# A change to a kernel

A Trainium2 kernel in raw Bass. Each change is traced through the code before it is run; then its result is given, and at the end why.

## The inputs

The reference program's inputs, by name, type and shape:

~~~text
L0_attn_x: float32 [4, 1024, 128]
L0_attn_W_in: float32 [256, 128]
L0_attn_W_state: float32 [128, 128]
L0_attn_W_dt: float32 [128, 128]
L0_attn_b_dt: float32 [128]
L0_attn_A_log: float32 [128]
L0_attn_W_C: float32 [128, 128]
L0_attn_D: float32 [128]
L0_attn_W_out: float32 [128, 128]
L0_ffn_gate_w: float32 [128, 8]
L0_ffn_gate_b: float32 [8]
L0_ffn_w1: float32 [8, 128, 512]
L0_ffn_b1: float32 [8, 512]
L0_ffn_w2: float32 [8, 512, 128]
L0_ffn_b2: float32 [8, 128]
L0_ffn_ln_g: float32 [128]
L0_ffn_ln_b: float32 [128]
L1_attn_xw: float32 [128]
L1_attn_rW: float32 [128, 128]
L1_attn_kW: float32 [128, 128]
L1_attn_vW: float32 [128, 128]
L1_attn_gW: float32 [128, 128]
L1_attn_r_la: float32 [64, 128]
L1_attn_r_lb: float32 [128, 64]
L1_attn_r_ll: float32 [128]
L1_attn_k_la: float32 [64, 128]
L1_attn_k_lb: float32 [128, 64]
L1_attn_k_ll: float32 [128]
L1_attn_v_la: float32 [64, 128]
L1_attn_v_lb: float32 [128, 64]
L1_attn_v_ll: float32 [128]
L1_attn_g_la: float32 [64, 128]
L1_attn_g_lb: float32 [128, 64]
L1_attn_g_ll: float32 [128]
L1_attn_d_la: float32 [64, 128]
L1_attn_d_lb: float32 [128, 64]
L1_attn_d_ll: float32 [128]
L1_attn_ln_w: float32 [8]
L1_attn_ln_b: float32 [8]
L1_attn_oW: float32 [128, 128]
L1_attn_init_state: float32 [16, 8, 8]
L1_attn_u: float32 [128]
L1_ffn_wg: float32 [8, 128]
L1_ffn_w1: float32 [8, 256, 128]
L1_ffn_w3: float32 [8, 256, 128]
L1_ffn_w2: float32 [8, 128, 256]
~~~

## The kernel

This version passes the check below. Parts that the changes do not touch are left out, as marked.

~~~python
from contextlib import ExitStack
import concourse.bass as bass
from concourse import mybir
F32 = mybir.dt.float32
F32R = mybir.dt.float32r
I32 = mybir.dt.int32
AX = mybir.AxisListType
ALU = mybir.AluOpType
ACT = mybir.ActivationFunctionType
P = 128
D = 128
NB, SEQ = 4, 1024
TOK = NB * SEQ
TILE = 512
SUB = TILE // P
NT = TOK // TILE
PAIRS = NT // 2
E = 8
FF = 512
# ... lines 20 to 22 left out
HEADS, HD = 16, 8
# ... lines 24 to 30 left out
GROUPS = TOK // P
# ... lines 32 to 48 left out
COL_WG = len(VECTORS)
COL_LNW = COL_WG + E
COL_LNB = COL_LNW + 1
COLS = COL_LNB + 1
SQUARES = ["Wu", "Wgate", "Wstate", "Wdt", "WC", "Wout", "rW", "kW", "vW", "gW", "oW"]
# ... lines 54 to 57 left out
    def __init__(self, eng, sem, before, held=None):
        self.eng, self.sem, self.before, self.held, self.n = eng, sem, before, held, 0
    def step(self, ins):
        ins.then_inc(self.sem, 1)
        self.n += 1
# ... lines 63 to 67 left out
class Layer:
# ... lines 69 to 71 left out
    def sb(self, name, shape, dt=F32):
        return self.ctx.enter_context(self.nc.sbuf_tensor(f"{self.name}_{name}", shape, dt))
# ... lines 74 to 87 left out
def clear(eng, res, slots_x, p, later):
# ... lines 89 to 91 left out
    eng.dma_start(slots_x[start * P:(start + n) * P, :].rearrange("(t p) d -> p t d", p=P),
                  res["zeros"][:, :, :].broadcast_to([P, n, D])).then_inc(later[f"slots_zeroed{p}"], 16)
def setup(nc, ins, x, res, ident, slots_x, later):
    with ExitStack() as ctx:
        L = Layer(nc, ctx, "setup")
# ... lines 97 to 102 left out
        def _(sp):
# ... lines 104 to 107 left out
            small(ident[:, :], ins["const_ident"])
            small(res["gate0"][:, :], ins["L0_ffn_gate_w"])
            small(res["gate_bias"][:, :], row(ins["L0_ffn_gate_b"]).broadcast_to([P, E]))
            small(res["before"][:, :], ins["const_before"])
            small(res["tile_start"][:, :], ins["const_tile_start"])
            small(res["post_g"][:, :], row(ins["L0_ffn_ln_g"]).broadcast_to([P, D]))
            small(res["post_b"][:, :], row(ins["L0_ffn_ln_b"]).broadcast_to([P, D]))
            sp.wait_ge(first_in, 16)
        @block.gpsimd
        def _(pool):
# ... lines 118 to 122 left out
            pool.memset(res["eps"][:, :], EPS)
# ... lines 124 to 127 left out
def first_loads(sp, ins, x, res, slots_x, later):
# ... lines 129 to 136 left out
    sp.dma_start(res["bias"][:, :], ins["L0_ffn_b2"].rearrange("(a e) f -> a (e f)", a=1).broadcast_to([P, E * D])).then_inc(later["bias_in"], 16)
QUARTERS = 4
ATTENTION_LOADS = 1 + 1 + 9 + 2 * len(LORAS) + 1 + 2 + len(VECTORS) + 1
def attention_loads(ins, res, block_diag, later):
# ... lines 141 to 155 left out
    for c, n in ((COL_LNW, "L1_attn_ln_w"), (COL_LNB, "L1_attn_ln_b")):
        load(raw_cols[c:c + 1, :].rearrange("a (h j) -> a h j", j=HD),
             ins[n].rearrange("(a b j) -> a b j", a=1, b=1).broadcast_to([1, HEADS, HD]))
# ... lines 159 to 168 left out
def attention_weights(nc, L, res, ident, block_diag, attention_in):
    raw_sq, raw_la, raw_lb = (res[n] for n in ("raw_sq", "raw_la", "raw_lb"))
    row_of_j = L.sb("row_of_j", [P, HD])
    t1, t2, t3 = (L.sb(n, [P, 1]) for n in ("t1", "t2", "t3"))
# ... lines 173 to 175 left out
    split, misc = L.sem("split"), L.sem("misc")
# ... lines 177 to 181 left out
    a_log = res["cols"][:, COL["L0_attn_A_log"]:COL["L0_attn_A_log"] + 1]
    place = lambda banks, k: banks[k // 4][0:jobs[k][3], (k % 4) * P:(k % 4) * P + jobs[k][2]]
    def transposes(pe, banks):
        assert len(jobs) <= 4 * len(banks)
        pe.wait_ge(attention_in, 16 * ATTENTION_LOADS)
        for k, (src, _dst, rows, _cols) in enumerate(jobs):
            pe.transpose(place(banks, k), src, ident[0:rows, 0:rows]).then_inc(weight_turned, 1)
    def copies(act, banks):
        for k, (_src, dst, _rows, _cols) in enumerate(jobs):
            act.wait_ge(weight_turned, min((k // 4 + 1) * 4, len(jobs)))
            act.copy(dst, place(banks, k)).then_inc(weight_copied, 1)
    def rates(act):
# ... lines 194 to 198 left out
        act.activation(t3[:, :], t2[:, :], ACT.Ln, bias=1.0).then_inc(acted, 1)
        act.wait_ge(summed, 2)
        act.activation(res["floor"][:, :], res["neg_rate"][:, :], ACT.Exp, scale=DT_MAX).then_inc(acted, 1)
    def spreads(dve):
        dve.wait_ge(attention_in, 16 * ATTENTION_LOADS)
        dve.tensor_reduce(row_of_j[:, :], ident[:, :].rearrange("p (h j) -> p j h", j=HD), AX.X, ALU.add).then_inc(split, 1)
        dve.wait_ge(split, 1)
        for j in range(HD):
            dve.tensor_scalar(res["spread"][:, j, :], block_diag[:, :], row_of_j[:, j:j + 1], None, ALU.mult)
    def negated(dve):
        dve.wait_ge(acted, 3)
        dve.scalar_tensor_tensor(t1[:, :], a_log, 0.0, t3[:, :], ALU.max, ALU.add).then_inc(summed, 1)
        dve.wait_ge(summed, 1)
        dve.tensor_scalar(res["neg_rate"][:, :], t1[:, :], RATE_EPS, -1.0, ALU.add, ALU.mult).then_inc(summed, 1)
    def head_matrices(pool):
        pool.wait_ge(attention_in, 16 * ATTENTION_LOADS)
        pool.memset(res["sel"][:, :, :], 0.0).then_inc(misc, 1)
        pool.wait_ge(misc, 1)
        for j in range(HD):
            pool.tensor_copy(res["sel"][:, j, :].rearrange("p (h j) -> p h j", j=HD)[:, :, j],
                             block_diag[:, :].rearrange("p (h j) -> p h j", j=HD)[:, :, j]).then_inc(misc, 1)
# ... lines 220 to 225 stand in the diff
    PARTITIONS = PARTS_OF[kinds]
    NPARTS = PARTS * len(kinds)
    ALL = range(NPARTS)
    STAGE = [p // PARTS for p in ALL]
    KIND = [kinds[STAGE[p]] for p in ALL]
    PART_GROUPS = [g for groups in PARTITIONS for g in groups]
    PART_TILES = [t for groups in PARTITIONS for t in tiles_of(groups)]
    GROUP0 = [sum(PART_GROUPS[STAGE[p] * PARTS:p]) for p in ALL]
    COL0 = [STAGE[p] * GROUPS + GROUP0[p] for p in ALL]
    TILE0 = [sum(PART_TILES[:p]) for p in range(NPARTS + 1)]
    SLOT0 = [TILE0[p] - TILE0[STAGE[p] * PARTS] for p in ALL]
    NTILES = TILE0[NPARTS]
    CH = {"gelu": FF // P, "swiglu": FI // P}
# ... lines 239 to 246 left out
    both, behind = len(kinds) > 1, PARTS
# ... lines 248 to 257 left out
    gate_of = {"gelu": res["gate0"][:, :], "swiglu": res["cols"][:, COL_WG:COL_WG + E]}
    base_of = {"gelu": res["e_temp"], "swiglu": res["e_one"]}
    with ExitStack() as ctx:
        L = Layer(nc, ctx, name)
        xn = L.sb("xn", [P, GROUPS, D])
        apart = res["raw_s2"][:, :, :].rearrange("p e f -> p (e f)").rearrange("p (g d) -> p g d", d=D)
        of = lambda t, first, p: t[:, first:first + PART_GROUPS[p], :]
        tokens = [of(xn, GROUP0[p], p) for p in range(PARTS)]
        if both:
            tokens += [of(apart, 0, behind), of(apart, PART_GROUPS[behind], behind + 1),
                       of(xn, 0, behind + 2), of(xn, 2 * PART_GROUPS[2], behind + 3)]
        NCOLS = len(kinds) * GROUPS
        st, mv = L.sb("st", [P, NCOLS, 6]), L.sb("mv", [P, NCOLS, 2])
        ve, rstd = L.sb("ve", [P, NCOLS]), L.sb("rstd", [P, NCOLS])
# ... lines 272 to 281 left out
        def by_part(n, shape, drawers, dt=F32, parts=ALL):
            dims = {p: [shape_of(d, p) for d in shape] for p in parts}
            size = {p: shaped_size(dims[p]) for p in parts}
            flat = {d: L.sb(f"{n}{d}", [P, max(size[p] for p in parts if drawers[p] == d)], dt) for d in sorted({drawers[p] for p in parts})}
# ... lines 286 to 305 left out
        xT = L.sb("xT", [P, XT, TILE])
        ended = L.sb("ended", [1, MOST_TILES, E])
        expert = L.sb("expert", [1, LAG + NTILES + BODY])
        packed = L.sb("packed", [1, 2, ITERS])
        words = L.sb("words", [1, ITERS], I32)
        xs = L.sb("xs", [P, 2 * BODY, D])
        pause = L.sb("pause", [P, SUB])
        xsT = [L.sb(f"xsT{k}", [P, SET, P]) for k in range(2)]
        weights = L.sb("weights", [P, BODY, WIDE if any_gelu else FF])
        hid = L.sb("hid", [P, RING, FF if any_gelu else FI])
        sil = L.sb("sil", [P, BANKS, FI]) if any_swiglu else None
        ys = [L.sb(f"ys{k}", [P, SET, D]) for k in range(2)]
        GELU_PARTS = [p for p in ALL if KIND[p] == "gelu"]
        st2, mv2, ve2, rstd2 = (kept(n, *shape, parts=GELU_PARTS) for n, shape in (("st2", (G, 6)), ("mv2", (G, 2)), ("ve2", (G,)), ("rstd2", (G,))))
        small = L.sb("back_small", [P, TOP * PART_GROUPS[0], D])
        halves = lambda t, g, first=0: [t[:, first + k * g:first + (k + 1) * g, :] for k in range(TOP)]
        beside_xn = lambda p: [t[:, 0:PART_GROUPS[p], :] for t in spare]
        back = [halves(small, PART_GROUPS[0]), beside_xn(1), halves(xn, PART_GROUPS[2]),
                halves(xn, PART_GROUPS[3], 2 * PART_GROUPS[2]) if both else halves(small, PART_GROUPS[3])]
        if both:
            back += [halves(apart, PART_GROUPS[behind]), beside_xn(behind + 1), halves(xn, PART_GROUPS[behind + 2]),
                     halves(xn, PART_GROUPS[behind + 3], 2 * PART_GROUPS[behind + 2])]
# ... lines 328 to 335 left out
        chain, held = L.sem("dve_chain"), L.sem("held")
# ... lines 337 to 350 left out
        out_ready, y_done = L.sem("out_ready"), L.sem("y_done")
# ... lines 352 to 357 left out
        shifted = L.sem("shifted")
# ... lines 359 to 361 left out
        later_weights = attention_weights(nc, L, res, ident, block_diag, begun["attention_in"]) if begun else None
# ... lines 363 to 452 left out
        def _(pe):
            def turn_tokens(p, q):
# ... lines 455 to 460 left out
                for s in range(SUB):
                    last = pe.transpose(early[p][q][:, s * P:(s + 1) * P], tokens[p][:, q * SUB + s, :], ident[:, :])
# ... lines 463 to 476 left out
            def turn_set(k, half, i, odd):
                pe.wait_ge(loaded, i * 16 + 16)
                pe.wait_ge(set_ready, k + 1)
                for j in range(SET):
                    last = pe.transpose(turn[:, j * P:(j + 1) * P], xs[:, odd * BODY + half * SET + j, :], ident[:, :])
# ... lines 482 to 491 left out
            def second_products(s, j, e, kind):
                pe.wait_ge(hid_ready, s + (1 + BANKS))
                if j % SET == 0:
                    pe.wait_ge(y_done, s + SET)
# ... lines 496 to 500 left out
                last.then_inc(out_ready, 1)
# ... lines 502 to 524 left out
            pe.sem_inc(out_ready, RING)
# ... lines 526 to 567 left out
        def _(act):
            def copy_set(k, half):
                act.wait_ge(turned, k + 1)
                act.wait_ge(h_ready, k * SET + SET)
                act.copy(xsT[half][:, :, :], turn[:, 0:SET * P].rearrange("p (j d) -> p j d", j=SET)).then_inc(set_ready, 1)
            def nonlinear(s, j, kind):
                act.wait_ge(h_ready, s + 1 + 2 * SET)
                if kind == "gelu":
                    act.wait_ge(out_ready, s + 1)
                    for c in range(CH[kind]):
                        last = act.activation(hid[:, j % RING, c * P:(c + 1) * P], hb[j][:, c * P:(c + 1) * P], ACT.Gelu,
                                              bias=weights[:, j, FF + c:FF + c + 1])
# ... lines 580 to 582 left out
            def store(k, odd, stage):
                act.wait_ge(y_done, k * SET + 3 * SET)
# ... lines 585 to 593 left out
            def copy_tokens(p, q):
# ... lines 595 to 597 left out
                act.copy(xT[:, n % XT, :], early[p][q][:, :]).then_inc(xt_copied, 1)
# ... lines 599 to 666 left out
        def _(dve):
            ch = Steps(dve, chain, 0, held)
            def stats(p):
# ... lines 670 to 681 left out
                dve.tensor_scalar(group(ve, p), mv[:, COL0[p]:COL0[p] + PART_GROUPS[p], 1], EPS, None, ALU.add).then_inc(var_ready, 1)
            def normalise(p):
                dve.wait_ge(rstd_ready, p + 1)
                for q in range(QUADS[p]):
                    for g in range(q * SUB, (q + 1) * SUB):
                        col = COL0[p] + g
                        last = dve.tensor_scalar(tokens[p][:, g, :], x[:, GROUP0[p] + g, :], mv[:, col, 0:1], rstd[:, col:col + 1], ALU.subtract, ALU.mult)
                    last.then_inc(xn_ready, 1)
            def route(p):
                dve.wait_ge(xt_used, QUAD0[p + 1] + XT)
                lg_ps = counts[p][:, 0:CW[p]].rearrange("p (g e) -> p g e", e=E)
                if KIND[p] == "gelu":
                    ch.step(dve.tensor_tensor(lg[p][:, :, :], lg_ps, res["gate_bias"][:, :].rearrange("p (a e) -> p a e", a=1)
                                              .broadcast_to([P, PART_GROUPS[p], E]), ALU.add))
# ... lines 696 to 702 left out
                dve.tensor_tensor(diff[p][:, :], top[p][:, :, 1], top[p][:, :, 0], ALU.subtract).then_inc(diff_ready, 1)
# ... lines 704 to 710 left out
                ch.step(dve.tensor_tensor(first[p][:, :, :], lg[p][:, :, :], top[p][:, :, 0:1].broadcast_to([P, PART_GROUPS[p], E]), ALU.is_equal))
            def gates(p):
                dve.wait_ge(e2_ready, p + 1)
                ch.settle()
                ch.step(dve.tensor_tensor(weight[p][:, :, :], first[p][:, :, :],
                                          e2[p][:, :].rearrange("p (s a) -> p s a", a=1).broadcast_to([P, PART_GROUPS[p], E]), ALU.max))
                ch.step(dve.tensor_scalar(diff[p][:, :], e2[p][:, :], 1.0, None, ALU.add))
                ch.settle()
                ch.step(dve.tensor_tensor(first[p][:, :, :], weight[p][:, :, :], mask[p][:, :, :], ALU.mult))
                ch.step(dve.reciprocal(den[p][:, :], diff[p][:, :]))
                ch.settle()
                ch.step(dve.tensor_tensor(gate[p][:, :, :], first[p][:, :, :],
                                          den[p][:, :].rearrange("p (s a) -> p s a", a=1).broadcast_to([P, PART_GROUPS[p], E]), ALU.mult))
                ch.settle()
                for k in range(TOP):
                    ch.step(dve.tensor_tensor(picked[p][:, k, :, :], pos[p][:, :, :],
                                              place[p][:, k, :].rearrange("p (g a) -> p g a", a=1).broadcast_to([P, PART_GROUPS[p], E]), ALU.is_equal))
                ch.settle()
                for k in range(TOP):
                    ch.step(dve.tensor_tensor(picked[p][:, k, :, :], picked[p][:, k, :, :], gate[p][:, :, :], ALU.mult))
                ch.settle()
                dve.tensor_reduce(own[p][:, :, :], picked[p][:, :, :, :], AX.X, ALU.add).then_inc(gates_ready, 1)
            def places(p):
# ... lines 734 to 766 left out
                dve.tensor_scalar(index[p][:, :, :], place[p][:, :, :], -1.0, None, ALU.add).then_inc(index_ready, 1)
# ... lines 768 to 790 left out
            def multiply(s, j):
                dve.wait_ge(sil_ready, s + (1 - TILE0[kinds.index("swiglu") * PARTS]))
                dve.wait_ge(out_ready, s + 1)
                dve.tensor_tensor(hid[:, j % RING, 0:FI], sil[:, j, :], hb[j][:, FI:2 * FI], ALU.mult).then_inc(hid_ready, 1)
            def output(k, half, kk, es, kind):
                dve.wait_ge(out_ready, k * SET + SET + RING)
                dve.wait_ge(stored[half], kk * 16 + 16)
                if kind == "gelu":
                    for n in range(SET):
                        y, o = ys[half][:, n, :], ob[half][:, n * D:(n + 1) * D]
                        dve.tensor_tensor(y, o, res["bias"][:, bass.ds(es[n] * D, D)], ALU.add).then_inc(y_done, 1)
                else:
                    dve.tensor_copy(ys[half][:, :, :], ob[half][:, 0:SET * D].rearrange("p (j d) -> p j d", j=SET)).then_inc(y_done, SET)
# ... lines 804 to 824 left out
            def combine(p, q):
# ... lines 826 to 829 left out
                for g in gs:
                    last = dve.scalar_tensor_tensor(y[0][:, g, :], y[1][:, g, :], own[p][:, 1, g:g + 1], y[0][:, g, :], ALU.mult, ALU.add)
# ... lines 832 to 834 left out
                if KIND[p] == "swiglu":
                    xt = x[:, GROUP0[p] + q * SUB:GROUP0[p] + (q + 1) * SUB, :]
                    dve.scalar_tensor_tensor(xt, y[0][:, wide, :], 0.5, xt, ALU.mult, ALU.add).then_inc(combined, 1)
            def norm(p, q):
# ... lines 839 to 851 left out
                dve.tensor_scalar(ve2[p][:, wide], mv2[p][:, wide, 1], EPS, None, ALU.add).then_inc(var2, 1)
                for g in gs:
                    last = dve.scalar_tensor_tensor(y[1][:, g, :], y[0][:, g, :], mv2[p][:, g, 0:1], res["post_g"][:, :], ALU.subtract, ALU.mult)
                ch.step(last)
            def finish(p, q):
# ... lines 857 to 862 left out
                dve.wait_ge(shifted, QUAD0[p] + q + 1)
                for g in gs:
                    xg = x[:, GROUP0[p] + g, :]
                    last = dve.scalar_tensor_tensor(xg, y[1][:, g, :], rstd2[p][:, g:g + 1], xg, ALU.mult, ALU.add)
                last.then_inc(combined, 1)
            dve.sem_inc(y_done, 2 * SET)
# ... lines 869 to 981 left out
        def _(pool):
# ... lines 983 to 988 left out
            rests, shifts = Steps(pool, rested, 0), Steps(pool, shifted, 0)
            def shift():
                xt = x[:, shifts.n * SUB:(shifts.n + 1) * SUB, :]
                shifts.step(pool.tensor_tensor(xt, xt, res["post_b"][:, :].rearrange("p (a d) -> p a d", a=1).broadcast_to([P, SUB, D]), ALU.add))
# ... lines 993 to 1119 left out
def state_space(nc, x, res, ident, swiglu_in):
    STEPS_OF_TIME = SEQ // TILE
    PAIRS = [range(b, b + 2) for b in range(0, NB, 2)]
    col = lambda n: res["cols"][:, COL[n]:COL[n] + 1]
    w = lambda n: res["sqT"][:, SQ[n], :]
    with ExitStack() as ctx:
        L = Layer(nc, ctx, "ssm")
        per_batch = lambda n, shape=(P, TILE): [L.sb(f"{n}{b}", list(shape)) for b in range(NB)]
        xn = per_batch("xn", (P, SUB, D))
# ... lines 1129 to 1134 left out
        bank_a = [L.bank(f"bank_a{b}") for b in range(NB)]
        bank_b = [L.bank(f"bank_b{b}") for b in range(NB)]
        names = ("var_ready", "rstd_ready", "xn_ready", "xt_ps", "xt_ready", "ug_ready", "u_ready", "tanh_done", "sg_done",
                 "dt_ready", "bt_ready", "abs_done", "exp_done", "ln_done", "max_done", "dt_done", "decay_done",
                 "scan_done", "y_ready", "gated", "z_ready", "out_ready", "added", "chain")
        (var_ready, rstd_ready, xn_ready, xt_ps, xt_ready, ug_ready, u_ready, tanh_done, sg_done, dt_ready, bt_ready,
         abs_done, exp_done, ln_done, max_done, dt_done, decay_done, scan_done, y_ready, gated, z_ready, out_ready,
         added, chain) = (L.sem(n) for n in names)
# ... lines 1143 to 1152 left out
        banks = bank_a + bank_b
        block = ctx.enter_context(nc.Block())
        @block.tensor
        def _(pe):
            pe.wait_ge(swiglu_in, 16 * 3 * QUARTERS)
            for n, (srcs, _dst) in enumerate(weights):
                if n >= len(banks):
                    pe.wait_ge(weights_copied, n - len(banks) + 1)
                for j, src in enumerate(srcs):
                    last = pe.transpose(banks[n % len(banks)][:, j * P:(j + 1) * P], src, ident[:, :])
                last.then_inc(weights_turned, 1)
            pe.wait_ge(weights_copied, len(weights))
            with pe.Fori(0, STEPS_OF_TIME) as k:
                c = k * NB
                for b in range(NB):
                    pe.wait_ge(xn_ready, c + b + 1)
                    for s in range(SUB):
                        last = pe.transpose(bank_a[b][:, s * P:(s + 1) * P], xn[b][:, s, :], ident[:, :])
                    last.then_inc(xt_ps, 1)
                for b in range(NB):
                    pe.wait_ge(xt_ready, c + b + 1)
                    pe.matmul(bank_a[b][:, :], w("Wu"), xT[b][:, :], start=True, stop=True)
                    pe.wait_ge(added, c + b + 1)
                    pe.matmul(bank_b[b][:, :], w("Wgate"), xT[b][:, :], start=True, stop=True).then_inc(ug_ready, 1)
                for b in range(NB):
                    pe.wait_ge(u_ready, c + b + 1)
                    pe.matmul(bank_a[b][:, :], w("Wdt"), u[b][:, :], start=True, stop=True).then_inc(dt_ready, 1)
                for b in range(NB):
                    pe.wait_ge(sg_done, c + b + 1)
                    pe.matmul(bank_b[b][:, :], w("Wstate"), u[b][:, :], start=True, stop=True).then_inc(bt_ready, 1)
                for b in range(NB):
                    pe.wait_ge(scan_done, c + b + 1)
                    pe.matmul(bank_a[b][:, :], w("WC"), h[b][:, :], start=True, stop=True).then_inc(y_ready, 1)
                for b in range(NB):
                    pe.wait_ge(z_ready, c + b + 1)
                    for s in range(SUB):
                        last = pe.matmul(bank_b[b][:, s * P:(s + 1) * P], sg[b][:, s * P:(s + 1) * P], w("Wout"), start=True, stop=True)
                    last.then_inc(out_ready, 1)
        @block.scalar
        def _(act):
            for n, (_srcs, dst) in enumerate(weights):
                act.wait_ge(weights_turned, n + 1)
                act.copy(dst, banks[n % len(banks)][:, :].rearrange("p (c d) -> p c d", d=dst.shape[-1])).then_inc(weights_copied, 1)
            for k in range(STEPS_OF_TIME):
                c = k * NB
                for b in range(NB):
                    act.wait_ge(xt_ps, c + b + 1)
                    act.copy(xT[b][:, :], bank_a[b][:, :]).then_inc(xt_ready, 1)
                for b in range(NB):
                    act.wait_ge(ug_ready, c + b + 1)
                    act.copy(u[b][:, :], bank_a[b][:, :]).then_inc(u_ready, 1)
                    act.activation(sg[b][:, :], bank_b[b][:, :], ACT.Tanh, scale=0.5).then_inc(tanh_done, 1)
                for b in range(NB):
                    act.wait_ge(dt_ready, c + b + 1)
                    act.activation(ab[b][:, :], bank_a[b][:, :], ACT.Abs, bias=col("L0_attn_b_dt")).then_inc(abs_done, 1)
# ... lines 1208 to 1210 left out
                for b in range(NB):
                    act.wait_ge(exp_done, c + b + 1)
                    act.activation(ab[b][:, :], ab[b][:, :], ACT.Ln, bias=1.0).then_inc(ln_done, 1)
# ... lines 1214 to 1216 left out
                if k + 1 < STEPS_OF_TIME:
                    for b in range(NB):
                        act.wait_ge(shift_ready, c + b + 1)
                        act.wait_ge(xt_ps, c + b + 1)
                        for s in range(SUB):
                            last = act.activation(xn[b][:, s, :], of_group(x, k + 1 + b * STEPS_OF_TIME, s), ACT.Identity,
                                                  bias=shift[b][:, s:s + 1], scale=rstd[k + 1][b][:, s:s + 1])
                        last.then_inc(xn_ready, 1)
        @block.vector
        def _(dve):
            for b in range(NB):
                last = dve.memset(carry[b][:, :], 0.0)
            last.then_inc(chain, 1)
            dve.sem_inc(added, NB)
            ch = Steps(dve, chain, 1)
            def stats(k, batches):
# ... lines 1233 to 1242 left out
                for b in batches:
                    dve.tensor_scalar(ve[k][b][:, :], mv[k][b][:, :, 1], EPS, None, ALU.add).then_inc(var_ready, 1)
            def normalise(b):
                dve.wait_ge(rstd_ready, b + 1)
                for s in range(SUB):
                    last = dve.tensor_scalar(xn[b][:, s, :], of_group(x, b * STEPS_OF_TIME, s), mv[0][b][:, s, 0:1],
                                             rstd[0][b][:, s:s + 1], ALU.subtract, ALU.mult)
# ... lines 1250 to 1253 left out
            for k in range(STEPS_OF_TIME):
                c = k * NB
                for b in range(NB):
                    dve.wait_ge(tanh_done, c + b + 1)
                    dve.scalar_tensor_tensor(sg[b][:, :], sg[b][:, :], 1.0, bank_b[b][:, :], ALU.add, ALU.mult).then_inc(sg_done, 1)
                    if k + 1 < STEPS_OF_TIME:
                        stats(k + 1, [b])
                for b in range(NB):
                    dve.wait_ge(dt_ready, c + b + 1)
                    dve.wait_ge(abs_done, c + b + 1)
                    dve.tensor_scalar(dt[b][:, :], bank_a[b][:, :], col("L0_attn_b_dt"), 0.0, ALU.add, ALU.max).then_inc(max_done, 1)
                for b in range(NB):
                    dve.wait_ge(ln_done, c + b + 1)
                    dve.wait_ge(max_done, c + b + 1)
                    dve.tensor_tensor(dt[b][:, :], dt[b][:, :], ab[b][:, :], ALU.add).then_inc(dt_done, 1)
                if k + 1 < STEPS_OF_TIME:
                    for b in range(NB):
                        dve.wait_ge(rstd_ready, (k + 1) * NB + b + 1)
                        dve.scalar_tensor_tensor(shift[b][:, :], mv[k + 1][b][:, :, 0], -1.0, rstd[k + 1][b][:, :], ALU.mult, ALU.mult)\
                            .then_inc(shift_ready, 1)
                for pair in PAIRS:
# ... lines 1275 to 1278 left out
                    for b in pair:
                        dve.wait_ge(bt_ready, c + b + 1)
                        ch.step(dve.scalar_tensor_tensor(nbt[b][:, :], dt[b][:, :], 1.0, bank_b[b][:, :], ALU.subtract, ALU.mult))
                    ch.settle()
                    for b in pair:
                        dve.tensor_tensor_scan(h[b][:, :], dt[b][:, :], nbt[b][:, :], carry[b][:, 0:1], ALU.mult, ALU.subtract)\
                            .then_inc(scan_done, 1)
                for b in range(NB):
                    dve.wait_ge(scan_done, c + b + 1)
                    ch.step(dve.tensor_copy(carry[b][:, :], h[b][:, TILE - 1:TILE]))
                for b in range(NB + 1):
                    if b < NB:
                        dve.wait_ge(y_ready, c + b + 1)
                        dve.scalar_tensor_tensor(sg[b][:, :], bank_a[b][:, :], 0.5, sg[b][:, :], ALU.mult, ALU.mult).then_inc(gated, 1)
                    if b > 0:
                        dve.wait_ge(gated, c + b)
                        dve.scalar_tensor_tensor(sg[b - 1][:, :], xT[b - 1][:, :], col("L0_attn_D"), sg[b - 1][:, :], ALU.mult, ALU.add)\
                            .then_inc(z_ready, 1)
                for b in range(NB):
                    dve.wait_ge(out_ready, c + b + 1)
                    xt = of_tile(x, k + b * STEPS_OF_TIME)
                    dve.tensor_tensor(xt, xt, bank_b[b][:, :].rearrange("p (s d) -> p s d", s=SUB), ALU.add).then_inc(added, 1)
# ... lines 1301 to 1305 left out
                    pool.tensor_tensor(rstd[k][b][:, :], ve[k][b][:, :], res["neg_half"][:, 0:SUB], ALU.pow).then_inc(rstd_ready, 1)
def receptance(nc, x, res, ident, block_diag):
    STEPS_OF_TIME = SEQ // TILE
    col = lambda n: res["cols"][:, COL[n]:COL[n] + 1]
    w = lambda n: res["sqT"][:, SQ[n], :]
    with ExitStack() as ctx:
        L = Layer(nc, ctx, "rwkv")
        per_batch = lambda n, shape=(P, TILE): [L.sb(f"{n}{b}", list(shape)) for b in range(NB)]
        xn = per_batch("xn", (P, SUB, D))
        xT = per_batch("xT", (P, TILE + 1))
        spare = lambda n: [res[n][:, :, :].rearrange("p a b -> p (a b)")[:, b * TILE:(b + 1) * TILE] for b in range(NB)]
        dx, lx = spare("raw_s1"), spare("raw_s3")
        tw = per_batch("tw", (P, 3, TILE + 1))
        q = {p: per_batch("q" + p) for p in LORAS}
# ... lines 1320 to 1325 stand in the diff
        bank_a = [L.bank(f"bank_a{b}") for b in range(NB)]
        bank_b = [L.bank(f"bank_b{b}") for b in range(NB)]
        S = {}
# ... lines 1329 to 1336 stand in the diff
        mid = lambda b: xT[b][:, 1:TILE + 1]
        T = lambda b, k: tw[b][:, k, 0:TILE]
        @block.tensor
        def _(pe):
            with pe.Fori(0, STEPS_OF_TIME) as k:
                c = k * NB
# ... lines 1343 to 1354 stand in the diff
                    pe.matmul(bank_a[b][0:LORA, :], res["laT"][:, 2, 0:LORA], lx[b][:, :], start=True, stop=True).then_inc(S["la_d"], 1)
                def expand(n, p):
                    pair, half = LA[p]
                    rows = slice(half * LORA, (half + 1) * LORA)
                    for b in range(NB):
                        if n == 0:
                            pe.wait_ge(S["tanh_d"], c + b + 1)
                        else:
                            pe.wait_ge(S["scaled"], k * (NP * NB) + (n - 1) * NB + b + 1)
                        pe.matmul(bank_a[b][:, :], res["lbT"][rows, pair, :], tw[b][rows, pair, 0:TILE], start=True, stop=True)\
                            .then_inc(S["lb_ready"], 1)
                def project(n, p):
                    for b in range(NB):
                        pe.wait_ge(S["xin_ready"], k * (NP * NB) + n * NB + b + 1)
                        if n == 0:
                            pe.wait_ge(S["tanh_vg"], c + b + 1)
                        else:
                            pe.wait_ge(S["copied"], k * (3 * NB) + (n - 1) * NB + b + 1)
                        pe.matmul(bank_b[b][:, :], w(p + "W"), q[p][b][:, :], start=True, stop=True).then_inc(S["proj_ready"], 1)
# ... lines 1374 to 1377 left out
                for b in range(NB):
                    pe.wait_ge(S["xin_ready"], k * (NP * NB) + 4 * NB + b + 1)
                    pe.matmul(bank_a[b][0:LORA, :], res["laT"][:, 2, 0:LORA], q["d"][b][:, :], start=True, stop=True).then_inc(S["la_d2"], 1)
                for b in range(NB):
                    pe.wait_ge(S["tanh_d2"], c + b + 1)
                    pe.wait_ge(S["sg_done"], c + b + 1)
                    pe.matmul(bank_b[b][:, :], res["lbT"][0:LORA, 2, :], tw[b][0:LORA, 2, 0:TILE], start=True, stop=True).then_inc(S["lb_d2"], 1)
                for b in range(NB):
                    pe.wait_ge(S["ruk_done"], c + b + 1)
                    pe.matmul(bank_a[b][:, :], block_diag[:, :], lx[b][:, :], start=True, stop=True).then_inc(S["bonus_ps"], 1)
                def values(j):
                    for b in range(NB):
                        if j == 0:
                            pe.wait_ge(S["bonus_done"], c + b + 1)
                            pe.wait_ge(S["vl_ready"], c + b + 1)
                        else:
                            pe.wait_ge(S["scan_done"], k * (HD * NB) + (j - 1) * NB + b + 1)
                        pe.matmul(bank_a[b][:, :], res["spread"][:, j, :], vh[b][:, :], start=True, stop=False)
                        pe.matmul(bank_a[b][:, :], res["spread"][:, j, :], vl[b][:, :], start=False, stop=True).then_inc(S["ve_ready"], 1)
# ... lines 1397 to 1418 stand in the diff
            for b in range(NB):
                last = act.activation(xT[b][:, TILE:TILE + 1], ident[:, 0:1], ACT.Copy, scale=0.0)
            last.then_inc(S["acts"], 1)
            act.wait_ge(S["acts"], 1)
            with act.Fori(0, STEPS_OF_TIME) as k:
                c = k * NB
                for b in range(NB):
# ... lines 1426 to 1432 stand in the diff
                    act.wait_ge(S["la_vg"], c + b + 1)
                    act.activation(T(b, 1), bank_b[b][:, :], ACT.Tanh).then_inc(S["tanh_vg"], 1)
                for b in range(NB):
                    act.wait_ge(S["la_d"], c + b + 1)
                    act.activation(tw[b][0:LORA, 2, 0:TILE], bank_a[b][0:LORA, :], ACT.Tanh).then_inc(S["tanh_d"], 1)
                for n, p in enumerate("rkv"):
                    for b in range(NB):
                        act.wait_ge(S["proj_ready"], k * (4 * NB) + n * NB + b + 1)
                        act.copy({"r": q["r"], "k": q["k"], "v": v}[p][b][:, :], bank_b[b][:, :]).then_inc(S["copied"], 1)
                for b in range(NB):
                    act.wait_ge(S["copied"], k * (3 * NB) + 2 * NB + b + 1)
                    act.copy(vh[b][:, :], v[b][:, :]).then_inc(S["vh_ready"], 1)
                for b in range(NB):
                    act.wait_ge(S["proj_ready"], k * (4 * NB) + 3 * NB + b + 1)
                    act.activation(q["g"][b][:, :], bank_b[b][:, :], ACT.Tanh, scale=0.5).then_inc(S["tanh_g"], 1)
                for b in range(NB):
                    act.wait_ge(S["la_d2"], c + b + 1)
                    act.activation(tw[b][0:LORA, 2, 0:TILE], bank_a[b][0:LORA, :], ACT.Tanh).then_inc(S["tanh_d2"], 1)
                for b in range(NB):
                    act.wait_ge(S["lb_d2"], c + b + 1)
                    act.activation(q["d"][b][:, :], bank_b[b][:, :], ACT.Exp, bias=col("L1_attn_d_ll")).then_inc(S["exp1"], 1)
                for b in range(NB):
                    act.wait_ge(S["exp1"], c + b + 1)
                    act.activation(q["d"][b][:, :], q["d"][b][:, :], ACT.Exp, scale=-1.0).then_inc(S["w_ready"], 1)
                for j in range(HD):
                    n = k * (HD * NB) + j * NB
                    for b in range(NB):
                        if j == 0 and b == 0:
                            act.wait_ge(S["carried"], k * (HD * NB) + 1)
                        if j >= 2:
                            act.wait_ge(S["m_done"], k * (HD * NB) + (j - 2) * NB + b + 1)
                        act.copy(tw[b][:, j % 2, 0:1], carry[b][:, j:j + 1]).then_inc(S["first_ready"], 1)
                    for b in range(NB):
                        act.wait_ge(S["first_ready"], n + b + 1)
# ... lines 1467 to 1477 stand in the diff
        @block.vector
        def _(dve):
            for b in range(NB):
                last = dve.tensor_copy(carry[b][:, :], res["state0"][:, :])
# ... lines 1482 to 1487 stand in the diff
                        last = dve.bn_stats(st[k][b][:, s, :], of_group(x, k + b * STEPS_OF_TIME, s))
                ch.step(last)
                ch.settle()
                for b in batches:
                    for s in range(SUB):
                        last = dve.bn_aggr(mv[k][b][:, s, :], st[k][b][:, s, :])
                ch.step(last)
                ch.settle()
                for b in batches:
                    dve.tensor_scalar(ve[k][b][:, :], mv[k][b][:, :, 1], EPS, None, ALU.add).then_inc(S["var_ready"], 1)
            def normalise(k, b):
                dve.wait_ge(S["rstd_ready"], k * NB + b + 1)
                if k:
                    dve.wait_ge(S["xt_ps"], (k - 1) * NB + b + 1)
                for s in range(SUB):
                    last = dve.tensor_scalar(xn[b][:, s, :], of_group(x, k + b * STEPS_OF_TIME, s), mv[k][b][:, s, 0:1],
                                             rstd[k][b][:, s:s + 1], ALU.subtract, ALU.mult)
# ... lines 1505 to 1508 left out
            for k in range(STEPS_OF_TIME):
                c = k * NB
                for n in range(NB + 1):
                    if n < NB:
                        dve.wait_ge(S["xt_ready"], c + n + 1)
                        dve.tensor_tensor(dx[n][:, :], xT[n][:, 0:TILE], mid(n), ALU.subtract).then_inc(S["dx_ready"], 1)
                    if n == 0:
                        continue
                    b = n - 1
                    dve.wait_ge(S["dx_ready"], c + b + 1)
                    dve.scalar_tensor_tensor(lx[b][:, :], dx[b][:, :], col("L1_attn_xw"), mid(b), ALU.mult, ALU.add).then_inc(S["lx_ready"], 1)
                def mix(n, p):
                    for b in range(NB):
                        dve.wait_ge(S["lb_ready"], k * (NP * NB) + n * NB + b + 1)
                        dve.scalar_tensor_tensor(q[p][b][:, :], bank_a[b][:, :], col(f"L1_attn_{p}_ll"), dx[b][:, :], ALU.add, ALU.mult)\
# ... lines 1524 to 1532 stand in the diff
                    dve.wait_ge(S["vh_ready"], c + b + 1)
                    dve.tensor_tensor(vl[b][:, :], v[b][:, :], vh[b][:, :].bitcast(F32), ALU.subtract).then_inc(S["vl_ready"], 1)
                for b in range(NB):
                    dve.wait_ge(S["tanh_g"], c + b + 1)
                    dve.scalar_tensor_tensor(q["g"][b][:, :], q["g"][b][:, :], 1.0, bank_b[b][:, :], ALU.add, ALU.mult).then_inc(S["sg_done"], 1)
                for b in range(NB):
                    dve.wait_ge(S["bonus_ps"], c + b + 1)
                    dve.tensor_tensor(v[b][:, :], v[b][:, :], bank_a[b][:, :], ALU.mult).then_inc(S["bonus_done"], 1)
                for j in range(HD):
                    n = k * (HD * NB) + j * NB
                    for b in range(NB):
                        dve.wait_ge(S["ve_ready"], n + b + 1)
                        dve.tensor_tensor(bank_a[b][:, :], q["k"][b][:, :], bank_a[b][:, :], ALU.mult).then_inc(S["kv_done"], 1)
                    for b in range(NB):
                        if j == 0:
                            dve.wait_ge(S["w_ready"], c + b + 1)
                            dve.wait_ge(S["carried"], k * (HD * NB) + 1)
                        if j >= 2:
                            dve.wait_ge(S["m_done"], k * (HD * NB) + (j - 2) * NB + b + 1)
                            dve.wait_ge(S["carried"], k * (HD * NB) + (j - 2) * NB + b + 2)
# ... lines 1553 to 1582 stand in the diff
                for b in range(NB):
                    pool.wait_ge(S["var_ready"], k * NB + b + 1)
                    pool.tensor_tensor(rstd[k][b][:, :], ve[k][b][:, :], res["neg_half"][:, 0:SUB], ALU.pow).then_inc(S["rstd_ready"], 1)
                for n, p in enumerate(LORAS):
                    for b in range(NB):
                        pool.wait_ge(S["scaled"], k * (NP * NB) + n * NB + b + 1)
                        pool.tensor_tensor(q[p][b][:, :], q[p][b][:, :], mid(b), ALU.add).then_inc(S["xin_ready"], 1)
                for j in range(HD):
                    n = k * (HD * NB) + j * NB
                    for b in range(NB):
                        pool.wait_ge(S["first_ready"], n + b + 1)
                        pool.wait_ge(S["scan_done"], n + b + 1)
                        if j >= 1:
                            pool.wait_ge(S["sum_done"], k * (HD * NB) + (j - 1) * NB + b + 1)
                        pool.tensor_tensor(T(b, 2), tw[b][:, j % 2, 0:TILE], q["r"][b][:, :], ALU.mult).then_inc(S["m_done"], 1)
def build(nc, ins, out, layers=6):
    with ExitStack() as ctx:
        def sb(name, shape, dt=F32):
            return ctx.enter_context(nc.sbuf_tensor(name, shape, dt))
        x = sb("x", [P, NT * SUB, D])
        ident = sb("ident", [P, P])
        block_diag = sb("block_diag", [P, P])
        res = {}
        for n, shape in (("sqT", [P, len(SQUARES), P]), ("laT", [P, 3, P]), ("lbT", [P, 3, P]),
                         ("sel", [P, HD, P]), ("head_mean", [P, P]), ("head_centre", [P, P]),
                         ("state0", [P, HD]), ("neg_rate", [P, 1]), ("floor", [P, 1]), ("eps", [P, 1]), ("neg_half", [P, MOST]),
# ... lines 1609 to 1611 left out
            res[n] = sb(n, shape)
        res["spread"] = sb("spread", [P, HD, P], F32R)
        res["cols"] = res["laT"][:, 2, LORA:LORA + COLS]
# ... lines 1615 to 1617 left out
        with ExitStack() as raw:
# ... lines 1619 to 1624 left out
            with ExitStack() as first:
                for n, shape in (("w1", [P, E, WIDE]), ("w2", [P, E * FF // P, D]), ("bias", [P, E * D])):
# ... lines 1627 to 1630 left out
                setup(nc, ins, x, res, ident, slots_x, later)
                if layers > 0:
                    mixture(nc, "gelu0", ("gelu",), x, res, ident, slots_x, slots_y, idle_first, later,
                            attention_loads(ins, res, block_diag, later), block_diag,
                            start=lambda sp: first_loads(sp, ins, x, res, slots_x, later))
                if layers > 1:
                    state_space(nc, x, res, ident, later["swiglu_in"])
                raw_only.close()
                if layers > 2:
                    mixture(nc, "gelu1", ("gelu", "swiglu"), x, res, ident, slots_x, slots_y, idle)
            if layers > 4:
                receptance(nc, x, res, ident, block_diag)
            if layers > 5:
                mixture(nc, "swiglu1", ("swiglu",), x, res, ident, slots_x, slots_y, idle, out=out)
# ... lines 1645 to 1651 left out
def kernel(**inputs):
# ... lines 1653 to 1660 left out
    given["const_block"] = _np.kron(_np.eye(HEADS, dtype=_np.float32), _np.ones((HD, HD), _np.float32))
# ... lines 1662 to 1671 left out
~~~

## The check

Each version is built for the chip and then run in the instruction-level simulator with its race detector on. The run must end, and the outputs must be finite and agree with the reference within bounds. A version can fail by a data race, a semaphore race, a deadlock, NaN or inf, wrong values, a read of memory that it has not written, or a refusal by the build. The simulator fills memory that was never written with NaN and refuses most reads of bytes that still belong to an earlier tile. The race detector takes semaphore waits and drains, with what follows from them, as order. Queue order serves between TensorE's matmuls and transposes, except in the row-tile case below; on another engine it does not order a compute instruction's write after an earlier compute instruction's read, whatever the distance. It also counts as data races, when nothing orders them, two engines on one PSUM bank and 32-partition quadrant, reads included; two matmuls from different row tiles of one tiling mode into one bank and quadrant; and two Pool instructions in which different Q7 cores both read or both write the same 16 partitions, the cores being counted from each operand's start partition. A wait on an engine's compute instruction covers its earlier compute instructions. Most reads of SBUF or PSUM bytes last written under another tensor's name are refused, padding included.

## Change 1, to the kernel above

~~~diff
--- before.py
+++ after.py
@@ -220,6 +220,8 @@
         pool.tensor_scalar_mul(res["head_mean"][:, :], block_diag[:, :], 1.0 / HD).then_inc(misc, 1)
         pool.wait_ge(misc, 2 + HD)
         pool.tensor_tensor(res["head_centre"][:, :], ident[:, :], res["head_mean"][:, :], ALU.subtract).then_inc(misc, 1)
+        pool.tensor_tensor(res["sel"][:, :, :], res["sel"][:, :, :],
+                           res["head_mean"][:, :].rearrange("p (a d) -> p a d", a=1).broadcast_to([P, HD, P]), ALU.subtract).then_inc(misc, 1)
     return {"transposes": transposes, "copies": copies, "rates": rates, "spreads": spreads, "negated": negated, "head_matrices": head_matrices}
 def mixture(nc, name, kinds, x, res, ident, slots_x, slots_y, spare, begun=None, prefetch=(), block_diag=None, out=None, start=None):
     STAGES = range(len(kinds))
@@ -1320,6 +1322,7 @@
         v = spare("raw_s2")
         vh, vl = ([L.sb(f"{n}{b}", [P, TILE], F32R) for b in range(NB)] for n in ("vh", "vl"))
         carry = per_batch("carry", (P, HD))
+        half_ln = L.sb("half_ln", [P, 2])
         y = [t[:, :] for t in per_batch("y")]
         per_step = lambda n, *shape: [per_batch(f"{n}{k}_", (P, *shape)) for k in range(STEPS_OF_TIME)]
         st, mv, ve, rstd = per_step("st", SUB, 6), per_step("mv", SUB, 2), per_step("ve", SUB), per_step("rstd", SUB)
@@ -1329,8 +1332,8 @@
         for n in ("var_ready", "rstd_ready", "xn_ready", "xt_ps", "xt_ready", "dx_ready", "lx_ready", "la_rk", "la_vg", "la_d",
                   "tanh_rk", "tanh_vg", "tanh_d", "lb_ready", "scaled", "xin_ready", "proj_ready", "copied", "tanh_g", "sg_done",
                   "la_d2", "tanh_d2", "lb_d2", "exp1", "w_ready", "ruk_done", "bonus_ps", "bonus_done",
-                  "vh_ready", "vl_ready", "ve_ready", "kv_done", "first_ready", "scan_done", "carried", "m_done", "sum_done", "y_done", "centred", "squared", "var_ps",
-                  "ln_done", "rs_done", "normed", "shifted", "o_ready", "out_ready", "added", "chain", "acts"):
+                  "vh_ready", "vl_ready", "ve_ready", "kv_done", "first_ready", "scan_done", "carried", "m_done", "sum_done", "squared", "var_ps",
+                  "ln_done", "rs_done", "normed", "o_ready", "out_ready", "added", "chain", "acts"):
             S[n] = L.sem(n)
         block = ctx.enter_context(nc.Block())
         NP = len(LORAS)
@@ -1343,12 +1346,12 @@
                 for b in range(NB):
                     pe.wait_ge(S["xn_ready"], c + b + 1)
                     for s in range(SUB):
-                        last = pe.transpose(bank_a[b][:, s * P:(s + 1) * P], xn[b][:, s, :], ident[:, :])
+                        last = pe.transpose(bank_b[b][:, s * P:(s + 1) * P], xn[b][:, s, :], ident[:, :])
                     last.then_inc(S["xt_ps"], 1)
                 for b in range(NB):
                     pe.wait_ge(S["lx_ready"], c + b + 1)
+                    pe.wait_ge(S["added"], c + b + 1)
                     pe.matmul(bank_a[b][:, :], res["laT"][:, 0, :], lx[b][:, :], start=True, stop=True).then_inc(S["la_rk"], 1)
-                    pe.wait_ge(S["added"], c + b + 1)
                     pe.matmul(bank_b[b][:, :], res["laT"][:, 1, :], lx[b][:, :], start=True, stop=True).then_inc(S["la_vg"], 1)
                 for b in range(NB):
                     pe.wait_ge(S["tanh_rk"], c + b + 1)
@@ -1397,22 +1400,25 @@
                 def head_sums(j):
                     for b in range(NB):
                         pe.wait_ge(S["m_done"], k * (HD * NB) + j * NB + b + 1)
-                        pe.matmul(bank_b[b][:, :], res["sel"][:, j, :], T(b, 2), start=j == 0, stop=j == HD - 1).then_inc(S["sum_done"], 1)
+                        pe.matmul(bank_b[b][:, :], res["sel"][:, j, :], T(b, 2), start=False, stop=j == HD - 1).then_inc(S["sum_done"], 1)
+                def bonuses():
+                    for b in range(NB):
+                        pe.wait_ge(S["bonus_done"], c + b + 1)
+                        pe.matmul(bank_b[b][:, :], res["head_centre"][:, :], v[b][:, :], start=True, stop=False)
                 for j in range(HD):
                     values(j)
-                    if j >= 1:
+                    if j == 0:
+                        bonuses()
+                    else:
                         head_sums(j - 1)
                 head_sums(HD - 1)
                 for b in range(NB):
-                    pe.wait_ge(S["y_done"], c + b + 1)
-                    pe.matmul(bank_a[b][:, :], res["head_centre"][:, :], y[b], start=True, stop=True).then_inc(S["centred"], 1)
-                for b in range(NB):
                     pe.wait_ge(S["squared"], c + b + 1)
-                    pe.matmul(bank_b[b][:, :], res["head_mean"][:, :], lx[b][:, :], start=True, stop=True).then_inc(S["var_ps"], 1)
+                    pe.matmul(bank_a[b][:, :], res["head_mean"][:, :], lx[b][:, :], start=True, stop=True).then_inc(S["var_ps"], 1)
                 for b in range(NB):
                     pe.wait_ge(S["o_ready"], c + b + 1)
                     for s in range(SUB):
-                        last = pe.matmul(bank_b[b][:, s * P:(s + 1) * P], y[b][:, s * P:(s + 1) * P], w("oW"), start=True, stop=True)
+                        last = pe.matmul(bank_a[b][:, s * P:(s + 1) * P], y[b][:, s * P:(s + 1) * P], w("oW"), start=True, stop=True)
                     last.then_inc(S["out_ready"], 1)
         @block.scalar
         def _(act):
@@ -1426,7 +1432,7 @@
                     act.wait_ge(S["xt_ps"], c + b + 1)
                     act.copy(xT[b][:, 0:1], xT[b][:, TILE:TILE + 1]).then_inc(S["acts"], 1)
                     act.wait_ge(S["acts"], c + b + 2)
-                    act.copy(mid(b), bank_a[b][:, :]).then_inc(S["xt_ready"], 1)
+                    act.copy(mid(b), bank_b[b][:, :]).then_inc(S["xt_ready"], 1)
                 for b in range(NB):
                     act.wait_ge(S["la_rk"], c + b + 1)
                     act.activation(T(b, 0), bank_a[b][:, :], ACT.Tanh).then_inc(S["tanh_rk"], 1)
@@ -1467,11 +1473,11 @@
                         act.wait_ge(S["scan_done"], n + b + 1)
                         act.copy(carry[b][:, j:j + 1], tw[b][:, j % 2, TILE:TILE + 1]).then_inc(S["carried"], 1)
                 for b in range(NB):
-                    act.wait_ge(S["centred"], c + b + 1)
-                    act.activation(lx[b][:, :], bank_a[b][:, :], ACT.Square).then_inc(S["squared"], 1)
+                    act.wait_ge(S["sum_done"], k * (HD * NB) + (HD - 1) * NB + b + 1)
+                    act.activation(lx[b][:, :], bank_b[b][:, :], ACT.Square).then_inc(S["squared"], 1)
                 for b in range(NB):
                     act.wait_ge(S["var_ps"], c + b + 1)
-                    act.activation(lx[b][:, :], bank_b[b][:, :], ACT.Ln, bias=res["eps"][:, 0:1]).then_inc(S["ln_done"], 1)
+                    act.activation(lx[b][:, :], bank_a[b][:, :], ACT.Ln, bias=res["eps"][:, 0:1]).then_inc(S["ln_done"], 1)
                 for b in range(NB):
                     act.wait_ge(S["ln_done"], c + b + 1)
                     act.activation(lx[b][:, :], lx[b][:, :], ACT.Exp, scale=-0.5).then_inc(S["rs_done"], 1)
@@ -1482,6 +1488,7 @@
             last.then_inc(S["carried"], 1)
             dve.sem_inc(S["added"], NB)
             ch = Steps(dve, S["chain"], 0)
+            ch.step(dve.tensor_scalar(half_ln[:, :], res["cols"][:, COL_LNW:COL_LNB + 1], 0.5, None, ALU.mult))
             def stats(k, batches):
                 for b in batches:
                     for s in range(SUB):
@@ -1524,9 +1531,10 @@
                             .then_inc(S["scaled"], 1)
                 for n, p in enumerate(LORAS):
                     mix(n, p)
-                    if n == 4:
+                    if n == 3:
                         for b in range(NB):
-                            dve.wait_ge(S["copied"], k * (3 * NB) + 2 * NB + b + 1)
+                            dve.wait_ge(S["copied"], k * (3 * NB) + NB + b + 1)
+                            dve.wait_ge(S["la_d"], c + b + 1)
                             dve.scalar_tensor_tensor(lx[b][:, :], q["r"][b][:, :], col("L1_attn_u"), q["k"][b][:, :], ALU.mult, ALU.mult)\
                                 .then_inc(S["ruk_done"], 1)
                 for b in range(NB):
@@ -1553,30 +1561,22 @@
                         dve.wait_ge(S["kv_done"], n + b + 1)
                         dve.tensor_tensor_scan(tw[b][:, j % 2, 1:TILE + 1], q["d"][b][:, :], bank_a[b][:, :], carry[b][:, j:j + 1],
                                                ALU.mult, ALU.add).then_inc(S["scan_done"], 1)
-                for b in range(NB):
-                    dve.wait_ge(S["sum_done"], k * (HD * NB) + (HD - 1) * NB + b + 1)
-                    dve.tensor_tensor(y[b], bank_b[b][:, :], v[b][:, :], ALU.add).then_inc(S["y_done"], 1)
                 if k + 1 < STEPS_OF_TIME:
                     stats(k + 1, range(NB))
                     for b in range(NB):
                         normalise(k + 1, b)
-                for n in range(NB + 2):
+                for n in range(NB + 1):
                     if n < NB:
                         dve.wait_ge(S["rs_done"], c + n + 1)
-                        dve.tensor_tensor(y[n], bank_a[n][:, :], lx[n][:, :], ALU.mult).then_inc(S["normed"], 1)
-                    if 0 <= n - 1 < NB:
+                        dve.scalar_tensor_tensor(y[n], bank_b[n][:, :], half_ln[:, 0:1], lx[n][:, :], ALU.mult, ALU.mult).then_inc(S["normed"], 1)
+                    if n >= 1:
                         b = n - 1
                         dve.wait_ge(S["normed"], c + b + 1)
-                        dve.tensor_scalar(y[b], y[b], res["cols"][:, COL_LNW:COL_LNW + 1], res["cols"][:, COL_LNB:COL_LNB + 1],
-                                          ALU.mult, ALU.add).then_inc(S["shifted"], 1)
-                    if n >= 2:
-                        b = n - 2
-                        dve.wait_ge(S["shifted"], c + b + 1)
-                        dve.scalar_tensor_tensor(y[b], q["g"][b][:, :], 0.5, y[b], ALU.mult, ALU.mult).then_inc(S["o_ready"], 1)
+                        dve.scalar_tensor_tensor(y[b], y[b], half_ln[:, 1:2], q["g"][b][:, :], ALU.add, ALU.mult).then_inc(S["o_ready"], 1)
                 for b in range(NB):
                     dve.wait_ge(S["out_ready"], c + b + 1)
                     xt = of_tile(x, k + b * STEPS_OF_TIME)
-                    dve.tensor_tensor(xt, xt, bank_b[b][:, :].rearrange("p (s d) -> p s d", s=SUB), ALU.add).then_inc(S["added"], 1)
+                    dve.tensor_tensor(xt, xt, bank_a[b][:, :].rearrange("p (s d) -> p s d", s=SUB), ALU.add).then_inc(S["added"], 1)
         @block.gpsimd
         def _(pool):
             for k in range(STEPS_OF_TIME):
~~~

### Trace

1. The diff in order.
- `head_matrices`: a Pool `tensor_tensor` subtracts `head_mean`, broadcast over HD, from `sel` in place and increments `misc`.
- `half_ln` [P, 2] is added in SBUF. `y_done`, `centred` and `shifted` are dropped.
- PE: the xn transposes go to `bank_b`, and the `added` wait moves ahead of the `la_rk` matmul.
- PE: `head_sums` uses `start=False`. New `bonuses()` writes `bank_b` with `start=True` from `v`, after `values(0)`. The centring matmul goes. The variance and `oW` matmuls go to `bank_a`.
- ACT: `mid` is copied from `bank_b`, Square reads `bank_b` after the last `sum_done`, and Ln reads `bank_a`.
- DVE: `half_ln` is made once. The `lx` product moves from n == 4 to n == 3, with waits on `copied` and `la_d`. The y sum goes, the normalising chain has two stages, and the residual reads `bank_a`.

2. Is the algebra of `sel` right? `sel[p, j, m]` is 1 for m = 8h+j and p in head h. Multiplying it by `head_mean` gives 1/8 for every m in the head of p, which is `head_mean` itself. So `sel_j` times the centring matrix is `sel_j - head_mean`. The bonus is multiplied by `head_centre`. The sum equals the old centred y.

3. Is the Pool write to `sel` ordered? With HD = 8, `misc` counts 1 for the memset, 8 for the copies and 1 for `head_mean`, 10 in all, and `pool.wait_ge(misc, 2 + HD)` waits for 10. Both inputs have landed. The neighbour `head_centre` reads `ident` and `head_mean` and writes another tensor. All operands are fp32 in SBUF, which Pool may access.

4. Is `half_ln` written before it is read? `ch.step(...)` raises `chain` to 1. The step count then carries on through `stats`, whose `ch.settle()` in `stats(1, range(NB))` comes before the first `normed` instruction at k = 0. The columns `COL_LNW` and `COL_LNB` are adjacent and were filled before this block. The old result was 0.5·g·(c·rs·w + b). The new one is (c·(0.5w)·rs + 0.5b)·g, the same value.

5. First banks of a step. At k = 0 the transposes write `bank_b[b]`. ACT copies it and increments `xt_ready`; DVE waits for that, makes dx, then lx, and `lx_ready` holds PE before the `la_vg` matmul rewrites `bank_b[b]`. `added` starts at 4 through `sem_inc`, so b + 1 = 1..4 is met. At k = 1 the wait needs 5..8, which the DVE residual adds of k = 0 supply, so the `bank_a` reads of those adds end before the `la_rk` write. The k = 1 transposes follow the PE waits on `o_ready`, and DVE issued those instructions after `normed`, the last `bank_b` read. This closes.

6. The earlier product into `lx` at n == 3. Its WAR partners are the PE matmuls for `la_rk`, `la_vg` and `la_d`. `dve.wait_ge(S["la_d"], c + b + 1)` covers the last, and with it the earlier two. Its inputs need the projected r and k: `copied` at k = 0 must reach 4+b+1 = 5..8, and r is 1..4. Could this deadlock? The copy of k needs `project(1, "k")`, which needs `xin_ready` for n = 1 and `copied` of r. Both rest on mixes 0 and 1, already issued. The exact interleaving of `expand` and `project` is left out, but mixes 0 to 3 precede the wait, and no printed wait of projection 1 needs anything later.

7. Did dropping the wait on v's copy open a race on v? `vl` is read after `vh_ready`, and ACT makes `vh` after waiting for v's copy. The in-place bonus write to v comes after `bonus_ps`. PE issued that matmul after `sg_done`, which DVE reaches after all its `vl` reads. This closes.

8. New write: `bonuses()` at j == 0. PE runs, for k = 0:
- `lb_d2` matmul into `bank_b[b]`, after `tanh_d2` and `sg_done`;
- `bonus_ps` matmul into `bank_a[b]`, after `ruk_done`;
- `values(0)` into `bank_a[b]`, after `bonus_done` and `vl_ready`;
- `bonuses()`: `pe.wait_ge(S["bonus_done"], c + b + 1)`, then `pe.matmul(bank_b[b][:, :], res["head_centre"][:, :], v[b][:, :], start=True, stop=False)`.

Who last reads the `lb_d2` result in `bank_b[b]`? ACT does: `act.wait_ge(S["lb_d2"], c + b + 1)`, then `act.activation(q["d"][b][:, :], bank_b[b][:, :], ACT.Exp, ...).then_inc(S["exp1"], 1)`. Is that read finished before the new write?

9. Tracing back from `bonus_done` = 1. The DVE instruction waits for `bonus_ps` ≥ 1. Earlier DVE waits include `tanh_g`, `vh_ready`, `lb_ready`, `copied` and `la_d`. The ACT events among them stop at `tanh_g`. On PE, before `bonus_ps`, the latest ACT event is `tanh_d2` = 4. ACT issues its four exp1 reads after the `tanh_d2` loop, so a wait on `tanh_d2` does not cover them. `vl_ready` leads to `vh_ready`, earlier still. Nothing in this chain contains `exp1` or `w_ready`.

10. Could another wait supply it? The old first write to `bank_b` after this point was `head_sums(0)`, behind `m_done` 1. Pool's `m_done` waits for `scan_done`, and DVE scans only after `dve.wait_ge(S["w_ready"], c + b + 1)`, which ACT raises after its wait on `exp1`. That path protected the bank. The new `bonuses()` stands between `values(0)` and `values(1)`, before any `scan_done` wait on PE. The printed PE lines from the `lb_d2` loop onward contain no wait on `exp1` or `w_ready`. So for b = 0..3 the exp1 read and the bonus write of the same 128 × 512 fp32 bank are unordered. The same holds at k = 1 with c = 4. Beyond the byte hazard, the Trainium skill's PSUM page says TensorE writing and ScalarE reading one bank and quadrant together is a collision, to be guarded by semaphore.

11. Accumulation flags. After `start=True` in `bonuses()`, eight `start=False` head sums add in `bank_b[b]`. No other start touches that bank until the next transposes. `values` uses `bank_a`. These numbers are sound if order holds.

12. The tail. Square reads `bank_b` after `sum_done` k·32+28+b+1, at k = 0 29..32, which is the last head sum. The variance matmul writes `bank_a` after `squared`; behind that stand `sum_done`, `m_done` and `scan_done` of j = 7, so the scan's read has ended. `oW` writes `bank_a` after `o_ready`, behind `normed`, `rs_done` and `ln_done`, so the Ln read is over. `y` is rewritten in place after the `normed` wait. All of this closes.

13. Weighing. Algebra, counts and tail banks hold. The one open place is the write of `bonuses()` into `bank_b[b]` against ACT's first Exp read of the `lb_d2` result. Its missing order is structural and met already at k = 0. A detector that counts only waits should report it, even if timing happened to favour the read. The forecast is a data race on PSUM, with wrong decay values as the consequence where the write overtakes.

Verdict before the run: it fails with a data race (chance of passing: 4 in 100).

### Result

The version failed with a data race.

~~~text
PsumBankConflict: PSUM bank conflict (core 0): PE WRITE(rwkv_bank_b0) and the earlier Activation READ(rwkv_bank_b0) both use PSUM bank 4, partitions 0-31, and nothing orders them: the earlier instruction is Activation instruction #1425 and engine PE is only synchronized with Activation instructions through #1424.
Prior Instruction I-21759 : ACT Activation wait:S[rwkv_lb_d2]>=R[Activation_tmp_21616] out=[dt.float32@rwkv_qd0_set:[[512, 128], [1, 512]]] in=[dt.float32@rwkv_bank_b0_set:[[512, 128], [1, 512]], dt.float32@laT_set+328:[[384, 128], [1, 1]], 1, 0] func=ActivationFunctionType.Exp  update:S[rwkv_exp1]++1
Current Instruction I-21351 :  PE Matmult wait:S[rwkv_bonus_done]>=R[PE_tmp_21098] out=[dt.float32@rwkv_bank_b0_set:[[512, 128], [1, 512]]] in=[dt.float32@raw_s2_set:[[2048, 128], [1, 512]], dt.float32@head_centre_set:[[128, 128], [1, 128]]] start_tensor_calc=True stop_tensor_calc=False tile_size=(128, 128) tile_position=(0, 0) 
~~~

## Trying a fix

Steps 8 to 10 of the trace found this fault. The earlier instruction #1425 is ACT's `Exp` read of `rwkv_bank_b0`, which raises `exp1`. PE is synchronized with ACT only through #1424 when its `bonus_done` wait releases the `head_centre` matmul into bank 4.

~~~diff
--- before.py
+++ after.py
@@ -1405,4 +1405,5 @@
                     for b in range(NB):
                         pe.wait_ge(S["bonus_done"], c + b + 1)
+                        pe.wait_ge(S["exp1"], c + b + 1)
                         pe.matmul(bank_b[b][:, :], res["head_centre"][:, :], v[b][:, :], start=True, stop=False)
                 for j in range(HD):
~~~

ACT raises `exp1` once per batch and step, so `c + b + 1` names the read of the same `bank_b[b]`, at both steps. Those reads need only the `lb_d2` matmuls, which PE issued before, so the wait closes no cycle. The increments come from one engine in order. No buffer or semaphore is added. The remaining risk is a fault behind the first, in the moved `lx` product or the tail banks, whose printed waits recount as sufficient. Chance of passing: 90 in 100.

The patched version passed the check.

The pass confirms that the `exp1` wait orders the Exp reads before the `bonuses()` writes and that no other reported fault lay behind it; the patched version was not run on a chip. The wait is per batch, so it cures the fault without surplus order. Each bonus matmul now waits for the read of its own bank. `values(1)` stood behind those reads already, through `scan_done` and DVE's `w_ready` wait. By the same path, issuing `bonuses()` between `values(1)` and `head_sums(0)` would also order the writes after the reads, without a new wait; that version was not run.

## Why change 1 failed

The Trainium skill's PSUM page gives the deciding rule: two engines on one bank and quadrant need order, reads included. Before the change the next writer of the bank was `head_sums(0)`, held by `m_done` through `scan_done` and DVE's `w_ready` wait, which follow `exp1`. A chip is exposed too: an overlap raises `PSUM_COLLISION` with wrong reads, and a completed overwrite feeds bonus values to the decay Exp.

The trace in hindsight. Steps 8 to 10 decided it, and they hold: they found the open read, the latest ACT event behind `bonus_done` and the lost `m_done` path.

Recounted: `misc` 10, `copied` 5..8, last `sum_done` 29..32.

The patched version settles, for the simulator, the algebra of step 2, the moved `lx` product of step 6 and the accumulation and tail of steps 11 and 12. Step 4 leaned on `ch.settle()`, whose body is left out, and step 6 on the unprinted interleaving of `expand` and `project`. The trace named no second fault, and the run showed none.

To carry over. When a new matmul becomes the first writer of a reused PSUM bank, find the last reader of the previous result on every engine and trace a wait to that read. The wait on the matmul's own operand, here `bonus_done`, need not cover it.
